# Rescheduling the query-split, second-norm and router stages over the sixteen sub-steps of the attention pipeline

A Trainium2 kernel in raw Bass, reviewed for correctness before it was run.

## The reference

~~~python
import numpy as np
import jax
import jax.numpy as jnp
def _softmax(x, axis=-1):
    return jax.nn.softmax(x, axis=axis)
def _gelu(x):
    return jax.nn.gelu(x, approximate=True)
def _silu(x):
    return jax.nn.silu(x)
def _sigmoid(x):
    return jax.nn.sigmoid(x)
def _layernorm(x, axis=-1, eps=1e-05):
    m = jnp.mean(x, axis=axis, keepdims=True)
    v = jnp.var(x, axis=axis, keepdims=True)
    return (x - m) / jnp.sqrt(v + eps)
def _scatter_add(tgt, idx, src, axis=0):
    return tgt.at[idx].add(src)
def _segment_sum(src, seg, n):
    return jax.ops.segment_sum(src, seg, n)
kernel_name = 'mk_flamingo_gated_d1_seqx_r8_fb990f'
def setup_inputs(seed: int=0):
    np.random.seed(seed)
    _w = jnp.asarray
    def _rec_inputs():
        import jax
        import jax.numpy as jnp
        _rk = jax.random.key(seed)
        x = 7.22e-05 + 1 * jax.random.normal(jax.random.fold_in(_rk, 1), (32, 64, 256), jnp.float32)
        _lenS = 64 - jax.random.randint(jax.random.fold_in(_rk, 7), (32,), 0, max(1, 64 // 4) + 1, jnp.int32)
        _lenS2 = 64 - jax.random.randint(jax.random.fold_in(_rk, 8), (32,), 0, max(1, 64 // 4) + 1, jnp.int32)
        _ctx_2048P = jax.random.normal(jax.random.fold_in(_rk, 11), (32, 16, 256), jnp.float32)
        _ctx_2048c = jax.random.dirichlet(jax.random.fold_in(_rk, 511), 0.3 * jnp.ones((16,), jnp.float32), (32, 64))
        _ctx_2048t = jnp.einsum('bsk,bkd->bsd', _ctx_2048c, _ctx_2048P)
        _ctx_2048t = _ctx_2048t * jax.lax.rsqrt(jnp.mean(jnp.square(_ctx_2048t)) + 1e-12) * 0.953939
        ctx_2048 = 4.13588e-05 + 0.999923 * (_ctx_2048t + 0.3 * jax.random.normal(jax.random.fold_in(_rk, 611), (32, 64, 256), jnp.float32))
        _g = jax.random.normal(jax.random.fold_in(_rk, 9001), (2, 1), jnp.float32)
        _g = jnp.sign(_g) * jnp.maximum(jnp.abs(_g), 1.0) + (_g == 0) * 1.0
        g_xattn = _g[0]
        g_ffn = _g[1]
        return (x, ctx_2048, g_xattn, g_ffn)
    x, ctx_2048, g_xattn, g_ffn = _rec_inputs()
    def _L0_xattn_setup():
        import jax, jax.numpy as jnp
        import numpy as np
        N_HEAD = 8
        key = jax.random.key(seed)
        k1, k2, k3 = jax.random.split(key, 3)
        B, D, L = (4, 128, 256)
        q = jax.random.normal(k1, (B, D, L), dtype=jnp.float32)
        k = jax.random.normal(k2, (B, D, L), dtype=jnp.float32)
        v = jax.random.normal(k3, (B, D, L), dtype=jnp.float32)
        gamma = jnp.ones((), dtype=jnp.float32)
        return {'q': q, 'k': k, 'v': v, 'gamma': gamma}
    _L0_xattn_all = _L0_xattn_setup()
    _L0_xattn_in = {k: v for k, v in _L0_xattn_all.items() if k in ('gamma',)}
    del _L0_xattn_all
    def _L0_ffn_setup():
        import jax, jax.numpy as jnp
        import numpy as np
        ALPHA = 1.702
        LIMIT = 7.0
        TOP_K = 4
        B, S, H = (1, 128, 256)
        E, D = (16, 256)
        key = jax.random.key(seed)
        ks = jax.random.split(key, 7)
        s = 0.02
        return {'hidden_states': jax.random.normal(ks[0], (B, S, H), dtype=jnp.float32), 'router_weight': jax.random.normal(ks[1], (E, H), dtype=jnp.float32) * s, 'router_bias': jax.random.normal(ks[2], (E,), dtype=jnp.float32) * s, 'gate_up_proj': jax.random.normal(ks[3], (E, H, 2 * D), dtype=jnp.float32) * s, 'gate_up_proj_bias': jax.random.normal(ks[4], (E, 2 * D), dtype=jnp.float32) * s, 'down_proj': jax.random.normal(ks[5], (E, D, H), dtype=jnp.float32) * s, 'down_proj_bias': jax.random.normal(ks[6], (E, H), dtype=jnp.float32) * s}
    _L0_ffn_all = _L0_ffn_setup()
    _L0_ffn_in = {k: v for k, v in _L0_ffn_all.items() if k in ('router_weight', 'router_bias', 'gate_up_proj', 'gate_up_proj_bias', 'down_proj', 'down_proj_bias')}
    del _L0_ffn_all
    return {'x': x, 'ctx_2048': ctx_2048, 'g_xattn': g_xattn, 'g_ffn': g_ffn, 'L0_xattn_gamma': _L0_xattn_in['gamma'], 'L0_ffn_router_weight': _L0_ffn_in['router_weight'], 'L0_ffn_router_bias': _L0_ffn_in['router_bias'], 'L0_ffn_gate_up_proj': _L0_ffn_in['gate_up_proj'], 'L0_ffn_gate_up_proj_bias': _L0_ffn_in['gate_up_proj_bias'], 'L0_ffn_down_proj': _L0_ffn_in['down_proj'], 'L0_ffn_down_proj_bias': _L0_ffn_in['down_proj_bias']}
def reference(x, ctx_2048, g_xattn, g_ffn, L0_xattn_gamma, L0_ffn_router_weight, L0_ffn_router_bias, L0_ffn_gate_up_proj, L0_ffn_gate_up_proj_bias, L0_ffn_down_proj, L0_ffn_down_proj_bias):
    import jax
    import jax.numpy as jnp
    def _L0_xattn_ref(q, k, v, gamma):
        import jax, jax.numpy as jnp
        import numpy as np
        N_HEAD = 8
        B, Dq, Lq = q.shape
        Dv, Lk = (v.shape[-2], v.shape[-1])
        h = N_HEAD
        dq = Dq // h
        dv = Dv // h
        qh = q.reshape(B, h, dq, Lq)
        kh = k.reshape(B, h, dq, Lk)
        vh = v.reshape(B, h, dv, Lk)
        scale = 1.0 / jnp.sqrt(jnp.asarray(dq, dtype=q.dtype))
        qk = jnp.einsum('bhdq,bhdl->bhql', qh, kh) * scale
        sm = jax.nn.softmax(qk, axis=-1)
        ret = jnp.einsum('bhql,bhdl->bhdq', sm, vh)
        ret = ret.reshape(B, Dv, Lq)
        return gamma * ret
    def _L0_ffn_ref(hidden_states, router_weight, router_bias, gate_up_proj, gate_up_proj_bias, down_proj, down_proj_bias):
        import jax, jax.numpy as jnp
        import numpy as np
        ALPHA = 1.702
        LIMIT = 7.0
        TOP_K = 4
        B, S, H = (1, 128, 256)
        E, D = (16, 256)
        batch, seq, hdim = hidden_states.shape
        x = hidden_states.reshape(-1, hdim)
        T = x.shape[0]
        logits = x @ router_weight.T + router_bias
        top_val, top_idx = jax.lax.top_k(logits, TOP_K)
        top_val = jax.nn.softmax(top_val, axis=-1)
        router_scores = jnp.zeros_like(logits).at[jnp.arange(T)[:, None], top_idx].set(top_val)
        gate_up = jnp.einsum('th,ehd->etd', x, gate_up_proj) + gate_up_proj_bias[:, None, :]
        gate = gate_up[..., ::2]
        up = gate_up[..., 1::2]
        gate = jnp.minimum(gate, LIMIT)
        up = jnp.clip(up, -LIMIT, LIMIT)
        glu = gate * jax.nn.sigmoid(gate * ALPHA)
        out = jnp.einsum('etd,edh->eth', (up + 1.0) * glu, down_proj) + down_proj_bias[:, None, :]
        out = out * router_scores.T[:, :, None]
        out = out.sum(axis=0)
        return out.reshape(batch, seq, hdim)
    x = x + jnp.tanh(g_xattn[0]) * _L0_xattn_ref(_layernorm(x, axis=-1), ctx_2048, ctx_2048, L0_xattn_gamma)
    x = x + jnp.tanh(g_ffn[0]) * _L0_ffn_ref(_layernorm(x, axis=-1), L0_ffn_router_weight, L0_ffn_router_bias, L0_ffn_gate_up_proj, L0_ffn_gate_up_proj_bias, L0_ffn_down_proj, L0_ffn_down_proj_bias)
    return x
_drawn_inputs = setup_inputs
def setup_inputs(seed=0):
    import zlib
    import numpy as np
    out = dict(_drawn_inputs(seed))
    spreads = {}
    factors = {'L0_ffn_router_weight': 2.862,
     'L0_ffn_router_bias': 25.836,
     'L0_ffn_gate_up_proj_bias': 34.473,
     'L0_ffn_down_proj_bias': 7.615}
    for name, (base, spread) in spreads.items():
        noise = np.random.default_rng([zlib.crc32(name.encode()), seed]).standard_normal(out[name].shape)
        drawn = base * np.exp(spread * noise) if base else spread * noise
        out[name] = jnp.asarray(drawn.astype(out[name].dtype))
    for name, factor in factors.items():
        out[name] = (out[name] * factor).astype(out[name].dtype)
    return out
~~~

## The kernel before

This version passed the check below.

Parts that the change does not touch are left out, as marked.

~~~python
from contextlib import ExitStack
import concourse.bass as bass
from concourse import mybir
F32 = mybir.dt.float32
BF16 = mybir.dt.bfloat16
U32 = mybir.dt.uint32
I32 = mybir.dt.int32
ALU = mybir.AluOpType
ACT = mybir.ActivationFunctionType
AX = mybir.AxisListType
IndexOnAxis = bass.IndirectOffsetOnAxis
P = 128
EPS = 1e-5
ALPHA = 1.702
LIMIT = 7.0
HEADS = 8
TOPK = 4
MROW = 96
MB_PARTS = 3
def flamingo_gated_kernel(nc, x, ctx_in, g_xattn, g_ffn, gamma, router_w, router_b,
                          gate_up, gate_up_b, down, down_b, out):
    NB, CH, L = x.shape
    DH = CH // HEADS
    E, H, F2 = gate_up.shape
    D = F2 // 2
    TOK = NB * CH
    NT = TOK // P
    PAIRS = 2 * HEADS
    HC = H // P
    SCALE = float(DH) ** -0.5
    NPROD = 6
    STK = NPROD * DH
    REGION = P + TOK
    ROWS = E * REGION + P
    YSLOTS = 12
    PW = H + E
    MT = (TOK * TOPK - E) // P + E
    MWORDS = (MT + 5) // 4
    SKIP = 2 * TOK * TOPK
# ... lines 40 to 43 left out
    stacks = nc.dram_tensor("stacks", [NT, 2 * NPROD, P, L], BF16, kind="Internal").ap()
    att_raw = nc.dram_tensor("att_raw", [NB * 2, P, L], F32, kind="Internal").ap()
    rden_dram = nc.dram_tensor("rden_dram", [NB * HEADS, L], F32, kind="Internal").ap()
    xd = nc.dram_tensor("xd", [ROWS, PW], F32, kind="Internal").ap()
    yd = nc.dram_tensor("yd", [TOPK * TOK, H], F32, kind="Internal").ap()
    with ExitStack() as stack:
        def sb(name, shape, dt):
            return stack.enter_context(nc.sbuf_tensor(name, shape, dt))
        def sem(name):
            return stack.enter_context(nc.semaphore(name))
        bank = [stack.enter_context(nc.psum_tensor(f"bank{i}", [P, 512], F32)) for i in range(8)]
        S1, ST = bank[0:2], bank[2:4]
        PV, MVB, HB, RB = bank[4:8]
        GU, XTB, ATB, YB = bank[0:2], bank[2], bank[3], bank[4:6]
# ... lines 58 to 154 left out
        S = {n: sem(n) for n in names}
# ... lines 156 to 178 left out
        LAST = NT + 5
# ... lines 180 to 220 left out
        def _(sp):
# ... lines 222 to 245 left out
            def body(s):
                t = None if s.loop else 2 * s.half + s.odd
                if s.on(3):
                    u, uh, r = s.tile(3)
# ... lines 250 to 253 left out
                if s.on(0):
                    stack_read(s, *s.tile(0), 1)
# ... lines 256 to 258 left out
                if s.on(-2) and (s.loop or t > -2):
                    u, uh, r = s.tile(-2)
# ... lines 261 to 265 left out
                if s.on(-1):
                    u, uh, r = s.tile(-1)
# ... lines 268 to 278 left out
                if s.on(3):
                    u, uh, r = s.tile(3)
# ... lines 281 to 286 left out
                if s.on(2):
                    u, uh, r = s.tile(2)
# ... lines 289 to 299 left out
                if s.on(-1):
                    if t == -1:
                        sp.wait_ge(S["stacks_set"], 2)
                    stack_read(s, *s.tile(-1), 0)
                if t == NT:
                    bias_load(bias_dn, down_b, 0)
                if s.on(0):
                    expert = s.tile(0)[0]
                    if s.on(0) and (s.loop or expert > 0):
                        sp.wait_ge(S["m_T_copied"], 2 * expert + 1)
                        settle(sp)
# ... lines 311 to 352 left out
        def _(pool):
# ... lines 354 to 391 left out
            def max_parts(s, b):
                n = 2 * s.tile(0)[0] + b
# ... lines 394 to 402 left out
                nc.gpsimd.tensor_tensor(mpart[:, b, 2], mrem[:, b], mpart[:, b, 1], ALU.subtract).then_inc(S["mpart_ready"], 1)
            def scatter_rows(s, choices):
                u, uh, r = s.tile(5)
                pool.wait_ge(S["route2"], u + 1)
                settle(pool)
                for k in choices:
                    nc.gpsimd.indirect_dma_start(out=xd, out_offset=IndexOnAxis(slots[:, r, k:k + 1], 0),
                                                 in_=pay[:, r], in_offset=None).then_inc(sc_out[r], 16)
            def body(s):
                t = None if s.loop else 2 * s.half + s.odd
                tail = not s.loop and t > NT
                if t == -1:
                    constants()
                if s.on(1):
                    max_parts(s, -1)
                if s.on(4):
                    u, uh, r = s.tile(4)
                    rstd(rs2, mv2, u, r, S["var2"], S["rstd2_link"], S["rstd2"])
                if s.on(5):
                    scatter_rows(s, range(TOPK) if tail else (0,))
                if s.on(-2):
                    u, uh, r = s.tile(-2)
                    pool.wait_ge(S["k1_ready"], u + 1)
                    nc.gpsimd.tensor_tensor(kr[:], cs[:, r], parts[:, r, K1], ALU.subtract).then_inc(S["kr_ready"], 1)
                    rstd(rs1, mv1, u, r, S["var1"], S["rstd1_link"], S["rstd1"])
                if s.on(0):
                    max_parts(s, 0)
                if s.on(3):
                    u, uh, r = s.tile(3)
                    pool.wait_ge(nat_in[r], 32 * (uh + 1))
                    pool.wait_ge(rdb_in, 16 * (u + 1))
                    link = chain(pool, S["x1_link"], 1, u)
                    link(nc.gpsimd.tensor_tensor(nat[:, r], nat[:, r], rdb[:], ALU.mult))
                    nc.gpsimd.tensor_tensor(xs[:, u], xs[:, u], nat[:, r], ALU.add).then_inc(S["x1_ready"], 1)
                if s.on(-2):
                    u, uh, r = s.tile(-2)
                    pool.wait_ge(S["q1_ready"], u + 1)
                    nc.gpsimd.tensor_tensor(qf[:], qf[:], parts[:, r, Q1], ALU.subtract).then_inc(S["rem_ready"], 1)
                if s.on(5) and not tail:
                    scatter_rows(s, (1,))
                if s.on(-2):
                    u, uh, r = s.tile(-2)
                    pool.wait_ge(S["k2_ready"], u + 1)
                    nc.gpsimd.tensor_tensor(parts[:, r, K3], kr[:], parts[:, r, K2], ALU.subtract)
                    pool.wait_ge(S["q2_ready"], u + 1)
                    nc.gpsimd.tensor_tensor(parts[:, r, Q3], qf[:], parts[:, r, Q2], ALU.subtract).then_inc(S["split_ready"], 1)
                if s.on(5) and not tail:
                    scatter_rows(s, (2, 3))
            steps(pool, body)
            def scatter(quarter, r):
                i, iq, slot, on = etile(quarter, r, 2)
                if on:
                    pool.wait_ge(S["y_copied"], i + 1)
                    settle(pool)
                    nc.gpsimd.indirect_dma_start(out=yd, out_offset=IndexOnAxis(idxc[:, slot:slot + 1], 0),
                                                 in_=ysb[:, slot], in_offset=None, bounds_check=TOPK * TOK - 1,
                                                 oob_is_err=False).then_inc(y_out[slot], 16)
            chunk_loop(pool, scatter)
        @block.scalar
        def _(act_e):
            def body(s):
                if not s.loop and 2 * s.half + s.odd == -1:
                    act_e.wait_ge(S["small_in"], 80)
                    nc.scalar.activation(gates[:, 0:2], gates[:, 0:2], ACT.Tanh).then_inc(S["gates_ready"], 1)
                if not s.loop and 2 * s.half + s.odd == 0:
                    act_e.wait_ge(S["wr_T"], 1)
                    nc.scalar.copy(wr[:], HB[:, 0:HC * E].rearrange("p (c e) -> p c e", c=HC)).then_inc(S["wr_ready"], 1)
                for b in range(2):
                    for j in range(HEADS):
                        if s.on(1):
                            u = s.tile(1)[0]
                            n = PAIRS * u + HEADS * b + j
                            act_e.wait_ge(S["scores_T"], n + 1)
                            wait(act_e, s, S["pv_ready"], 2 * (2 * u + b - 1) + j // 4 + 1)
                            nc.scalar.activation(prob[:, j], ST[j % 2][:], ACT.Exp, scale=SCALE).then_inc(S["exp_ready"], 1)
                        at = HEADS * b + j
                        if s.on(-2):
                            u, uh, r = s.tile(-2)
                            if at == 5:
                                act_e.wait_ge(cs_in[r], 16 * (uh + 1))
                                wait(act_e, s, parts_out[r], 48 * uh)
                                wait(act_e, s, S["split_ready"], u)
                                nc.scalar.copy(parts[:, r, K1], cs[:, r]).then_inc(S["k1_ready"], 1)
                            if at == 9:
                                act_e.wait_ge(S["rstd1"], u + 1)
                                wait(act_e, s, S["split_ready"], u)
                                nc.scalar.activation(qf[:], xs[:, u], ACT.Identity, scale=rs1[:, r, 1:2],
                                                     bias=rs1[:, r, 2:3]).then_inc(S["q_ready"], 1)
                            if at == 10:
                                act_e.wait_ge(S["q_ready"], u + 1)
                                nc.scalar.copy(parts[:, r, Q1], qf[:]).then_inc(S["q1_ready"], 1)
                            if at == 9:
                                act_e.wait_ge(S["kr_ready"], u + 1)
                                nc.scalar.copy(parts[:, r, K2], kr[:]).then_inc(S["k2_ready"], 1)
                            if at == 13:
                                act_e.wait_ge(S["rem_ready"], u + 1)
                                nc.scalar.copy(parts[:, r, Q2], qf[:]).then_inc(S["q2_ready"], 1)
                        if at == 4 and s.on(4):
                            u, uh, r = s.tile(4)
                            act_e.wait_ge(S["rstd2"], u + 1)
                            wait(act_e, s, sc_out[r], 16 * TOPK * uh)
                            nc.scalar.activation(pay[:, r, 0:H], xs[:, u], ACT.Identity, scale=rs2[:, r, 1:2],
                                                 bias=rs2[:, r, 2:3]).then_inc(S["h_ready"], 1)
                        if at == 8 and s.on(0):
                            t, th, r = s.tile(0)
                            act_e.wait_ge(S["v_T"], t + 1)
                            wait(act_e, s, S["pv_ready"], 4 * (t - 1))
                            nc.scalar.copy(vt[:, r, :, :, 0:DH],
                                           HB[:, 0:2 * P].rearrange("p (c j v) -> p c j v", c=2, j=PAIRS)).then_inc(S["v_T_copied"], 1)
                        if j == 3 and (s.on(0) if b else s.on(1)):
                            n = 2 * s.tile(0)[0] + b - 1
                            rm = (b - 1) % 2
                            slot = (2 * s.odd + b - 1) % 4
                            act_e.wait_ge(S["m_T"], n + 1)
                            wait(act_e, s, mrow_in[(slot - 2) % 4], 16 * ((s.half if 2 * s.odd + b - 1 >= 0 else s.half - 1) + (1 if slot >= 2 else 0)))
                            nc.scalar.copy(mT[:, rm], MVB[0:MB_PARTS * PAIRS, 0:P // 2].bitcast(BF16)).then_inc(S["m_T_copied"], 1)
                        if j == 3 and (s.on(1) if b else s.on(2)):
                            n = 2 * s.tile(0)[0] + b - 3
                            act_e.wait_ge(S["pv_ready"], 2 * (n + 1))
                            wait(act_e, s, o_out, 16 * n)
                            nc.scalar.copy(osb[:], PV[:]).then_inc(S["o_copied"], 1)
                        if j == 4:
                            if s.on(0) if b else s.on(1):
                                n = 2 * s.tile(0)[0] + b - 1
                                slot = (2 * s.odd + b - 1) % 4
                                act_e.wait_ge(S["m_T_copied"], n + 1)
                                act_e.dma_start(stk[MROW:MROW + MB_PARTS, slot, 0], mT[:, (b - 1) % 2]).then_inc(mrow_in[slot], 16)
                            if s.on(1) if b else s.on(2):
                                n = 2 * s.tile(0)[0] + b - 3
                                act_e.wait_ge(S["o_copied"], n + 1)
                                act_e.dma_start(att_raw[bass.ds(2 * n, 2)].rearrange("a p l -> p a l"),
                                                osb[:].rearrange("p (a l) -> p a l", a=2)).then_inc(o_out, 16)
                        if at == 7 and s.on(4):
                            u = s.tile(4)[0]
                            act_e.wait_ge(S["h_T"], u + 1)
                            wait(act_e, s, S["logits"], u)
                            nc.scalar.copy(hT[:], HB[:, 2 * P:4 * P].rearrange("p (c q) -> p c q", c=HC)).then_inc(S["h_T_copied"], 1)
            steps(act_e, body)
            act_e.wait_ge(S["wts_link"], 1)
            nc.scalar.activation(wts[:], wts[:], ACT.Exp).then_inc(S["exp_w"], 1)
            def expert_act(quarter, r):
                i, iq, slot, on = etile(quarter, r, -1)
                if on:
                    act_e.wait_ge(S["x_T"], i + 1)
                    if not isinstance(i, int) or i >= 2:
                        act_e.wait_ge(S["gu_ready"], i - 1)
                    nc.scalar.copy(xT[:, slot % 2], XTB[:, 0:H]).then_inc(S["x_T_copied"], 1)
                i, iq, slot, on = etile(quarter, r, 0)
                if on:
                    act_e.wait_ge(S["gate_ready"], i + 1)
                    if not isinstance(i, int) or i >= 2:
                        act_e.wait_ge(S["act_ready"], i - 1)
                    nc.scalar.activation(glu[:, slot % 2], gub[:, slot % 2, :, 0], ACT.Sigmoid, scale=ALPHA).then_inc(S["sig_ready"], 1)
                i, iq, slot, on = etile(quarter, r, 1)
                if on:
                    act_e.wait_ge(S["act_T"], i + 1)
                    if not isinstance(i, int) or i >= 2:
                        act_e.wait_ge(S["y_ready"], i - 1)
                    nc.scalar.copy(actT[:, slot % 2], ATB[:, 0:D]).then_inc(S["act_T_copied"], 1)
            chunk_loop(act_e, expert_act)
        @block.vector
        def _(dve):
            nc.vector.memset(PV[:], 0.0)
            def route(s, at):
                u, uh, r = s.tile(4)
                if s.on(4):
                    done = 10 * u
                    if at == 10:
                        dve.wait_ge(S["logits"], u + 1)
                        nc.vector.tensor_tensor(lg[:], RB[:, 0:E], br[:], ALU.add).then_inc(S["route_link"], 1)
                    if at == 11:
                        dve.wait_ge(S["route_link"], done + 1)
                        settle(dve)
                        nc.vector.max(best[:], lg[:]).then_inc(S["route_link"], 1)
                    if at == 12:
                        dve.wait_ge(S["route_link"], done + 2)
                        nc.vector.tensor_copy(top[:, bass.ds(u, 1)], best[:].unsqueeze(1))
                        nc.vector.max_index(tidx[:], best[:], lg[:]).then_inc(S["route_link"], 1)
                        dve.wait_ge(S["route_link"], done + 3)
                        nc.vector.tensor_copy(tidf[:], tidx[:, 0:TOPK]).then_inc(S["route_link"], 1)
                    if at == 13:
                        dve.wait_ge(S["route_link"], done + 4)
                        nc.vector.tensor_tensor(hot[:], e_iota, tidf[:].unsqueeze(2).to_broadcast([P, TOPK, E]),
                                                ALU.is_equal).then_inc(S["route_link"], 1)
                    if at == 14:
                        dve.wait_ge(S["route_link"], done + 5)
                        with nc.allow_low_precision("counts up to 16"):
                            nc.vector.tensor_reduce(pick[:, r], hot[:].rearrange("p k e -> p e k"), AX.X, ALU.add).then_inc(S["route_link"], 1)
                        nc.vector.tensor_tensor(tmp[:], hot[:], k_base, ALU.mult).then_inc(S["route_link"], 1)
                    if at == 15:
                        dve.wait_ge(S["route_link"], done + 7)
                        nc.vector.tensor_tensor(seen[:, 1 - r], seen[:, r], pick[:, r], ALU.add).then_inc(S["route1"], 1)
                        nc.vector.tensor_reduce(dst[:], tmp[:].rearrange("p k e -> p e k"), AX.X, ALU.add).then_inc(S["route_link"], 1)
                u, uh, r = s.tile(5)
                if s.on(5):
                    done = 10 * u + 8
                    if at == 0:
                        dve.wait_ge(S["route_link"], done)
                        settle(dve)
                        nc.vector.tensor_scalar(pay[:, r, H:PW].bitcast(U32), dst[:], tok_f[:, bass.ds(u, 1)], None, ALU.add)
                    if at == 2:
                        dve.wait_ge(S["ranks"], u + 1)
                        nc.vector.tensor_tensor(slot_base[:], RB[:, E:2 * E], e_region, ALU.add).then_inc(S["route_link"], 1)
                    if at == 3:
                        dve.wait_ge(S["route_link"], done + 1)
                        nc.vector.tensor_tensor(tmp[:], hot[:], slot_base[:].unsqueeze(1).to_broadcast([P, TOPK, E]),
                                                ALU.mult).then_inc(S["route_link"], 1)
                    if at == 4:
                        dve.wait_ge(S["route_link"], done + 2)
                        with nc.allow_low_precision("whole numbers under 2 ** 24"):
                            nc.vector.tensor_reduce(slots[:, r], tmp[:], AX.X, ALU.add).then_inc(S["route2"], 1)
            def body(s):
                if not s.loop and 2 * s.half + s.odd == -1:
                    nc.vector.memset(stk[:, :, 1].bitcast(U32), 0xBF80BF80).then_inc(S["stacks_set"], 1)
                if not s.loop and 2 * s.half + s.odd == 1:
                    dve.wait_ge(S["consts"], 1)
                    dve.wait_ge(S["gates_ready"], 1)
                    nc.vector.tensor_tensor(gates[:, 2:3], gates[:, 0:1], gates[:, 2:3], ALU.mult).then_inc(S["gates_ready"], 1)
                    dve.wait_ge(S["gates_ready"], 2)
                for at in range(PAIRS):
                    b, j = divmod(at, HEADS)
                    if s.on(0):
                        t = s.tile(0)[0]
                        dve.wait_ge(S["scores"], PAIRS * t + at + 1)
                        if j == 0:
                            wait(dve, s, S["mpart_ready"], 2 * t + b - 1)
                        nc.vector.tensor_reduce(mx[:, b, 2 * j:2 * j + 2], S1[j % 2][:].rearrange("p (c l) -> p c l", c=2),
                                                AX.X, ALU.max).then_inc(S["max_ready"], 1)
                    if s.on(4) and at == 0:
                        u, uh, r = s.tile(4)
                        dve.wait_ge(S["x1_ready"], u + 1)
                        nc.vector.bn_stats(st2[:], xs[:, u]).then_inc(S["stats2_link"], 1)
                    if s.on(4) and at == 1:
                        u, uh, r = s.tile(4)
                        dve.wait_ge(S["stats2_link"], u + 1)
                        settle(dve)
                        nc.vector.bn_aggr(mv2[:, r], st2[:]).then_inc(S["stats2"], 1)
                    if s.on(-2) and at == 5:
                        u, uh, r = s.tile(-2)
                        if s.loop or u >= 4:
                            dve.wait_ge(S["x_in_late"], 16 * (NT - 4))
                        elif u >= 2:
                            dve.wait_ge(S["x_in_next"], 32)
                        else:
                            dve.wait_ge(S["x_in"], 32)
                        nc.vector.bn_stats(st1[:], xs[:, u]).then_inc(S["stats1_link"], 1)
                    if s.on(-2) and at == 6:
                        u, uh, r = s.tile(-2)
                        dve.wait_ge(S["stats1_link"], u + 1)
                        settle(dve)
                        nc.vector.bn_aggr(mv1[:, r], st1[:]).then_inc(S["stats1"], 1)
                    if s.on(4) and at == 2:
                        u, uh, r = s.tile(4)
                        dve.wait_ge(S["stats2"], u + 1)
                        nc.vector.tensor_scalar(rs2[:, r, 0:1], mv2[:, r, 1:2], EPS, None, ALU.add).then_inc(S["var2"], 1)
                    if s.on(-2) and at == 7:
                        u, uh, r = s.tile(-2)
                        dve.wait_ge(S["stats1"], u + 1)
                        nc.vector.tensor_scalar(rs1[:, r, 0:1], mv1[:, r, 1:2], EPS, None, ALU.add).then_inc(S["var1"], 1)
                    if s.on(2) and at == 13:
                        u, uh, r = s.tile(2)
                        dve.wait_ge(nat_in[r], 32 * (uh + 1))
                        wait(dve, s, S["rd_out"], 16 * (u - 1))
                        nc.vector.reciprocal(rden[:, r], den[:, r]).then_inc(S["pow_link"], 1)
                    if s.on(2) and at == 14:
                        u, uh, r = s.tile(2)
                        dve.wait_ge(S["pow_link"], u + 1)
                        nc.vector.tensor_scalar(rden[:, r], rden[:, r], gates[:, 2:3], None, ALU.mult).then_inc(S["rden_ready"], 1)
# ... lines 671 to 739 left out
                    if not isinstance(i, int) or i >= 2:
                        dve.wait_ge(S["act_T"], i - 1)
                    nc.vector.scalar_tensor_tensor(act[:, slot % 2], up, 1.0, glu[:, slot % 2], ALU.add, ALU.mult).then_inc(S["act_ready"], 1)
            chunk_loop(dve, expert_dve)
            for u in range(0, NT, 2):
                for k in range(TOPK):
                    for v in (u, u + 1):
                        if k == 0:
                            dve.wait_ge(yk_in[v % YSLOTS], 16 * (v // YSLOTS + 1))
                        else:
                            dve.wait_ge(S["sum_link"], 3 * u + 2 * (k - 1) + (v - u) + 1)
                        ins = nc.vector.scalar_tensor_tensor(xs[:, v], yk[:, v % YSLOTS, k], wts[:, v, k:k + 1],
                                                             xs[:, v], ALU.mult, ALU.add)
                        ins.then_inc(S["sum_link"] if k < TOPK - 1 else S["fin_ready"], 1)
        @block.tensor
        def _(pe):
            pe.wait_ge(S["consts"], 1)
            pe.wait_ge(S["small_in"], 80)
            for c in range(HC):
                ins = nc.tensor.transpose(HB[:, c * E:(c + 1) * E], wr_nat[:, c * P:(c + 1) * P], ident[0:E, 0:E])
            ins.then_inc(S["wr_T"], 1)
            pe.wait_ge(S["wr_ready"], 1)
            def value_product(s, n, lag, b, quad, c):
                u, uh, r = s.tile(lag)
                if c == 0:
                    pe.wait_ge(S["exp_ready"], HEADS * n + 4 * quad + 4)
                    if quad == 0:
                        wait(pe, s, S["o_copied"], n)
                        pe.wait_ge(S["v_T_copied"], u + 1)
                for jj in range(4):
                    j = 4 * quad + jj
                    ins = nc.tensor.matmul(PV[32 * jj:32 * jj + 2 * DH, quad * L:(quad + 1) * L],
                                           vt[:, r, c, HEADS * b + j], prob[:, j, c * L:(c + 1) * L],
                                           start=(c == 0), stop=(c == 1))
                if c == 1:
                    ins.then_inc(S["pv_ready"], 1)
            def body(s):
                t = s.tile(0)[0]
                for at in range(PAIRS):
                    b, j = divmod(at, HEADS)
                    if s.on(1):
                        u, uh, r = s.tile(1)
                        slot = 2 * r + b
                        n = PAIRS * u + at
                        if j == 0:
                            pe.wait_ge(mrow_in[slot], 16 * (uh + 1))
                        wait(pe, s, S["exp_ready"], n - 1)
                        for c in range(2):
                            ins = nc.tensor.matmul(ST[j % 2][:, c * L:(c + 1) * L],
                                                   stk[:, slot, 1, j, c * P:(c + 1) * P],
                                                   stk[:, slot, 0, j], start=True, stop=True)
                        ins.then_inc(S["scores_T"], 1)
                    if s.on(0):
                        t, th, r = s.tile(0)
                        slot = 2 * r + b
                        if j == 0:
                            pe.wait_ge(stk_in[slot], 16 * (th + 1))
                        wait(pe, s, S["max_ready"], PAIRS * t + at - 1)
                        for c in range(2):
                            ins = nc.tensor.matmul(S1[j % 2][:, c * L:(c + 1) * L],
                                                   stk[0:MROW, slot, 0, j, c * P:(c + 1) * P],
                                                   stk[0:MROW, slot, 1, j], start=True, stop=True)
                        ins.then_inc(S["scores"], 1)
                    if at == 0 and s.on(5):
                        u, uh, r = s.tile(5)
                        pe.wait_ge(S["route1"], u + 1)
                        nc.tensor.matmul(RB[:, E:2 * E], before[:], pick[:, r], start=True, stop=False)
                        nc.tensor.matmul(RB[:, E:2 * E], ones[:], seen[:, r], start=False, stop=True).then_inc(S["ranks"], 1)
                    if at == 4 and s.on(0):
                        t, th, r = s.tile(0)
                        pe.wait_ge(cv_in[r], 16 * (th + 1))
                        wait(pe, s, S["v_T_copied"], t)
                        for c in range(2):
                            ins = nc.tensor.transpose(HB[:, c * P:(c + 1) * P], cv[:, r, c * P:(c + 1) * P], ident[:])
                        ins.then_inc(S["v_T"], 1)
                    if j == 3 and (s.on(0) if b else s.on(1)):
                        n = 2 * t + b - 1
                        pe.wait_ge(S["mpart_ready"], n + 1)
                        wait(pe, s, S["m_T_copied"], n)
                        settle(pe)
                        nc.tensor.transpose(MVB[0:MB_PARTS * PAIRS, 0:P // 2].bitcast(BF16),
                                            mpart[:, (b - 1) % 2].rearrange("p s j -> p (s j)"),
                                            identb[:]).then_inc(S["m_T"], 1)
                    if at == 6 and s.on(4):
                        u, uh, r = s.tile(4)
                        pe.wait_ge(S["h_ready"], u + 1)
                        wait(pe, s, S["h_T_copied"], u)
                        for c in range(HC):
                            ins = nc.tensor.transpose(HB[:, (2 + c) * P:(3 + c) * P], pay[:, r, c * P:(c + 1) * P], ident[:])
                        ins.then_inc(S["h_T"], 1)
                    if at == 9 and s.on(4):
                        u = s.tile(4)[0]
                        pe.wait_ge(S["h_T_copied"], u + 1)
                        wait(pe, s, S["route1"], u)
                        wait(pe, s, S["route_link"], 10 * u - 1)
                        for c in range(HC):
                            ins = nc.tensor.matmul(RB[:, 0:E], hT[:, c], wr[:, c], start=(c == 0), stop=(c == HC - 1))
                        ins.then_inc(S["logits"], 1)
                    if j in (1, 2):
                        lag = 1 if b else 2
                        if s.on(lag):
                            value_product(s, 2 * t + b - 3, lag, (b - 3) % 2, 1, j - 1)
                    if j in (5, 6) and s.on(1):
                        value_product(s, 2 * t + b - 2, 1, b, 0, j - 5)
            steps(pe, body)
            pe.wait_ge(S["route2"], NT)
            nc.tensor.matmul(RB[:, 0:E], ones[:], seen[:, NT % 2], start=True, stop=True).then_inc(S["counts"], 1)
            pe.wait_ge(S["tile_rows_T"], 1)
            nc.tensor.transpose(MVB[0:1, 0:MT], ntab[0:MT, 2:3], ident[0:MT, 0:MT])
            nc.tensor.transpose(MVB[0:1, P:P + MT], ntab[0:MT, 3:4], ident[0:MT, 0:MT]).then_inc(S["tile_rows_T"], 1)
            pe.wait_ge(S["table_ready"], 1)
            pe.wait_ge(S["w_in"], 32 * E)
            turn = {}
            def expert_pe(quarter, r):
                if r == 0:
                    turn["expert"] = experts_of(pe, quarter)
                i, iq, slot, on = etile(quarter, r, 0)
                if on:
                    e = turn["expert"](r)
                    pe.wait_ge(S["x_T_copied"], i + 1)
                    if not isinstance(i, int) or i >= 2:
                        pe.wait_ge(S["gate_ready"], i - 1)
                    for c in range(HC):
                        ins = nc.tensor.matmul(GU[slot % 2][:], xT[:, slot % 2, c * P:(c + 1) * P], wgu[:, e, c],
                                               start=(c == 0), stop=(c == HC - 1))
                    ins.then_inc(S["gu_ready"], 1)
                i, iq, slot, on = etile(quarter, r, -1)
                if on:
                    pe.wait_ge(xt_in[slot], 16 * (iq + 1))
                    if not isinstance(i, int) or i >= 1:
                        pe.wait_ge(S["x_T_copied"], i)
                    for c in range(HC):
                        ins = nc.tensor.transpose(XTB[:, c * P:(c + 1) * P], xt[:, slot, c * P:(c + 1) * P], ident[:])
                    ins.then_inc(S["x_T"], 1)
                i, iq, slot, on = etile(quarter, r, 2)
                if on:
                    e = turn["expert"](r - 2)
                    pe.wait_ge(S["act_T_copied"], i + 1)
                    if not isinstance(i, int) or i >= 2:
                        pe.wait_ge(S["y_copied"], i - 1)
                    for c in range(HC):
                        ins = nc.tensor.matmul(YB[slot % 2][:, 0:H], actT[:, slot % 2, c * P:(c + 1) * P], wdn[:, e, c],
                                               start=(c == 0), stop=(c == HC - 1))
                    ins.then_inc(S["y_ready"], 1)
                i, iq, slot, on = etile(quarter, r, 1)
                if on:
                    pe.wait_ge(S["act_ready"], i + 1)
                    if not isinstance(i, int) or i >= 1:
                        pe.wait_ge(S["act_T_copied"], i)
                    for c in range(HC):
                        ins = nc.tensor.transpose(ATB[:, c * P:(c + 1) * P], act[:, slot % 2, c * P:(c + 1) * P], ident[:])
                    ins.then_inc(S["act_T"], 1)
            chunk_loop(pe, expert_pe)
_INS = ["x", "ctx_2048", "g_xattn", "g_ffn", "L0_xattn_gamma", "L0_ffn_router_weight", "L0_ffn_router_bias",
        "L0_ffn_gate_up_proj", "L0_ffn_gate_up_proj_bias", "L0_ffn_down_proj", "L0_ffn_down_proj_bias"]
def kernel(**inputs):
    import numpy as np
    import concourse.bacc as bacc
    from concourse.bass_utils import run_bass_kernel_spmd
    nc = bacc.Bacc("TRN2", target_bir_lowering=False, num_devices=1)
    arrays, args = {}, []
    for name in _INS:
        a = np.ascontiguousarray(inputs[name])
        if a.ndim == 0:
            a = a.reshape(1, 1)
        arrays[f"in_{name}"] = a
        args.append(nc.dram_tensor(f"in_{name}", a.shape, mybir.dt.from_np(a.dtype), kind="ExternalInput").ap())
    out = nc.dram_tensor("out_x", inputs["x"].shape, F32, kind="ExternalOutput").ap()
    flamingo_gated_kernel(nc, *args, out)
    r = run_bass_kernel_spmd(nc, [arrays], core_ids=[0])
    return r.results[0]["out_x"]
~~~

## The change

The change moves side work in the software pipeline to later sub-steps, so that ScalarE, TensorE and VectorE meet their inputs with less stalling between the score, max and exp operations. The query normalisation and its bf16 split move two sub-steps later on ScalarE, as does the second layernorm's output with its transpose, evacuation and logits product. The router's VectorE chain follows one sub-step later, with its last two groups sharing sub-step 15. Semaphores and wait values stay as they were; only the positions change.

~~~diff
--- before.py
+++ after.py
@@ -482,23 +482,23 @@
                                 act_e.wait_ge(cs_in[r], 16 * (uh + 1))
                                 wait(act_e, s, parts_out[r], 48 * uh)
                                 wait(act_e, s, S["split_ready"], u)
                                 nc.scalar.copy(parts[:, r, K1], cs[:, r]).then_inc(S["k1_ready"], 1)
-                            if at == 9:
+                            if at == 11:
                                 act_e.wait_ge(S["rstd1"], u + 1)
                                 wait(act_e, s, S["split_ready"], u)
                                 nc.scalar.activation(qf[:], xs[:, u], ACT.Identity, scale=rs1[:, r, 1:2],
                                                      bias=rs1[:, r, 2:3]).then_inc(S["q_ready"], 1)
-                            if at == 10:
+                            if at == 12:
                                 act_e.wait_ge(S["q_ready"], u + 1)
                                 nc.scalar.copy(parts[:, r, Q1], qf[:]).then_inc(S["q1_ready"], 1)
                             if at == 9:
                                 act_e.wait_ge(S["kr_ready"], u + 1)
                                 nc.scalar.copy(parts[:, r, K2], kr[:]).then_inc(S["k2_ready"], 1)
-                            if at == 13:
+                            if at == 15:
                                 act_e.wait_ge(S["rem_ready"], u + 1)
                                 nc.scalar.copy(parts[:, r, Q2], qf[:]).then_inc(S["q2_ready"], 1)
-                        if at == 4 and s.on(4):
+                        if at == 6 and s.on(4):
                             u, uh, r = s.tile(4)
                             act_e.wait_ge(S["rstd2"], u + 1)
                             wait(act_e, s, sc_out[r], 16 * TOPK * uh)
                             nc.scalar.activation(pay[:, r, 0:H], xs[:, u], ACT.Identity, scale=rs2[:, r, 1:2],
@@ -531,9 +531,9 @@
                                 n = 2 * s.tile(0)[0] + b - 3
                                 act_e.wait_ge(S["o_copied"], n + 1)
                                 act_e.dma_start(att_raw[bass.ds(2 * n, 2)].rearrange("a p l -> p a l"),
                                                 osb[:].rearrange("p (a l) -> p a l", a=2)).then_inc(o_out, 16)
-                        if at == 7 and s.on(4):
+                        if at == 9 and s.on(4):
                             u = s.tile(4)[0]
                             act_e.wait_ge(S["h_T"], u + 1)
                             wait(act_e, s, S["logits"], u)
                             nc.scalar.copy(hT[:], HB[:, 2 * P:4 * P].rearrange("p (c q) -> p c q", c=HC)).then_inc(S["h_T_copied"], 1)
@@ -566,26 +566,26 @@
             def route(s, at):
                 u, uh, r = s.tile(4)
                 if s.on(4):
                     done = 10 * u
-                    if at == 10:
+                    if at == 11:
                         dve.wait_ge(S["logits"], u + 1)
                         nc.vector.tensor_tensor(lg[:], RB[:, 0:E], br[:], ALU.add).then_inc(S["route_link"], 1)
-                    if at == 11:
+                    if at == 12:
                         dve.wait_ge(S["route_link"], done + 1)
                         settle(dve)
                         nc.vector.max(best[:], lg[:]).then_inc(S["route_link"], 1)
-                    if at == 12:
+                    if at == 13:
                         dve.wait_ge(S["route_link"], done + 2)
                         nc.vector.tensor_copy(top[:, bass.ds(u, 1)], best[:].unsqueeze(1))
                         nc.vector.max_index(tidx[:], best[:], lg[:]).then_inc(S["route_link"], 1)
                         dve.wait_ge(S["route_link"], done + 3)
                         nc.vector.tensor_copy(tidf[:], tidx[:, 0:TOPK]).then_inc(S["route_link"], 1)
-                    if at == 13:
+                    if at == 14:
                         dve.wait_ge(S["route_link"], done + 4)
                         nc.vector.tensor_tensor(hot[:], e_iota, tidf[:].unsqueeze(2).to_broadcast([P, TOPK, E]),
                                                 ALU.is_equal).then_inc(S["route_link"], 1)
-                    if at == 14:
+                    if at == 15:
                         dve.wait_ge(S["route_link"], done + 5)
                         with nc.allow_low_precision("counts up to 16"):
                             nc.vector.tensor_reduce(pick[:, r], hot[:].rearrange("p k e -> p e k"), AX.X, ALU.add).then_inc(S["route_link"], 1)
                         nc.vector.tensor_tensor(tmp[:], hot[:], k_base, ALU.mult).then_inc(S["route_link"], 1)
@@ -819,16 +819,16 @@
                         settle(pe)
                         nc.tensor.transpose(MVB[0:MB_PARTS * PAIRS, 0:P // 2].bitcast(BF16),
                                             mpart[:, (b - 1) % 2].rearrange("p s j -> p (s j)"),
                                             identb[:]).then_inc(S["m_T"], 1)
-                    if at == 6 and s.on(4):
+                    if at == 8 and s.on(4):
                         u, uh, r = s.tile(4)
                         pe.wait_ge(S["h_ready"], u + 1)
                         wait(pe, s, S["h_T_copied"], u)
                         for c in range(HC):
                             ins = nc.tensor.transpose(HB[:, (2 + c) * P:(3 + c) * P], pay[:, r, c * P:(c + 1) * P], ident[:])
                         ins.then_inc(S["h_T"], 1)
-                    if at == 9 and s.on(4):
+                    if at == 11 and s.on(4):
                         u = s.tile(4)[0]
                         pe.wait_ge(S["h_T_copied"], u + 1)
                         wait(pe, s, S["route1"], u)
                         wait(pe, s, S["route_link"], 10 * u - 1)
~~~

## The check

The check is the build for the chip, then a run in the instruction-level simulator with its race detector on. The run must end, and the outputs must be finite and agree with the reference within bounds. The ways it can end:

A. it passes
B. a data race: two accesses to the same memory (SBUF, PSUM or DRAM) that nothing orders, a PSUM bank conflict among them
C. a semaphore race: a wait that different increments can meet, or an increment or clear that is not ordered with a wait and can change what the wait sees
D. deadlock or hang: instructions wait on each other for ever, whether the build finds the cycle, the simulator stops, or the run times out
E. NaN or inf turns up in an output or on the way
F. wrong values: finite, but they differ from the reference by more than the check allows
G. a read of memory that was never written or still holds another tile's data, or an access out of bounds
H. the build refuses the kernel: no space, an operand or instruction that the hardware rules do not allow, or a check of the builder such as low-precision accumulation
I. the chip stops the program with an error

## The review, before the run

**Query split (tile −2).** ScalarE now runs K1 at 5, K2 at 9, `qf` at 11, Q1 at 12 and Q2 at 15. GpSimd does kr, `rstd1`, `max_parts(s, 0)`, x1, the remainder (`q1_ready`), then K3 and Q3 (`k2_ready`, `q2_ready`). K2 waits only on `kr_ready`, which precedes everything GpSimd needs from Q1. `qf` is single, and its rewrite waits for `split_ready` ≥ u. Safe.

**Deadlock.** TensorE at 11 first does the `m_T` transpose, which needs `max_parts(s, 0)`; that sits before the `q1_ready` wait on GpSimd. The logits product then waits for `h_T_copied` from ScalarE at 9, which needs `h_T` from TensorE at 8, which needs `h_ready` from ScalarE at 6. VectorE waits for logits at 11, after its own max 11. TensorE's `max_ready` waits up to 11 reach back two sub-steps, so they need at most max 9. In the visible streams every edge points backwards. SP's omitted lines store parts one step later.

**Router counts.** `route_link` still gets ten increments per tile in the same order. At 15 the pick/tmp block stands before the seen/dst block, which waits for `done + 7`. `tmp`, `hot`, `pick` and `seen` keep their order.

**Bank RB.** The logits write columns 0:E while VectorE may read E:2E. `wait(pe, s, S["route_link"], 10 * u - 1)` orders the previous `slot_base` read before it. The next ranks product waits for `route1`, which follows the `lg` read. Safe.

**`pay` and `hT`.** `pay` waits for `rstd2` and `sc_out[r]`; `hT` waits for `logits` ≥ u. Safe.

**Bank HB, the least trusted place.** Two streams share this 2 KiB bank. Columns 0:2P take the v transposes (TensorE at 4) and are read by ScalarE at 8. Columns 2P:4P take the h transposes and are read into `hT`. Both cover all 128 partitions, hence every quadrant.

Before, the h transposes ran at TensorE 6 and ScalarE's `hT` copy at 7 waited for `h_T`. The v copy at 8 followed in ScalarE's stream, so it came after the h transposes. That wait separated the v read from the h write.

Now the h transposes are at TensorE 8 and the `hT` copy is at ScalarE 9, behind the v copy at 8. The v copy waits only for `act_e.wait_ge(S["v_T"], t + 1)`, set by TensorE at 4, and for an old `pv_ready`. ScalarE's exp 8 needs `scores_T` 8, which TensorE issues before the h transposes, so it gives no order.

In the other direction, the h transposes wait for `h_ready` (ScalarE at 6) and `h_T_copied` ≥ u, the previous tile. TensorE's `scores_T` 8 needs `exp_ready` ≥ 16(t−1)+7, which is exp 6. `value_product` asks only `v_T_copied` ≥ t, while this copy makes it t+1. Nothing puts the copy before the transposes.

With NT = 16, tiles 0 and −4 are both active for t = 4 to 15, so twelve steps have the unordered pair. The columns are disjoint, but the Trainium skill's PSUM page says TensorE writing and ScalarE reading one bank and quadrant at once is a collision even at disjoint columns. The values need not be wrong under a lucky schedule; the missing order is a fault for the race detector.

The following v transpose is safe: TensorE passes the `h_T_copied` wait at 11 first.

**Shapes, build, numerics.** No operand, dtype or allocation changes, and no new read of unwritten memory.

The repair is to move the v copy after the `hT` copy, or to make the h transposes wait for `v_T_copied` ≥ t+1 while tile 0 is active, with a check that ScalarE reaches that copy without needing `h_T`.

Chances: A 9%, B 82%, C 2%, D 4%, E 0.5%, F 1%, G 0.5%, H 0.5%, I 0.5%.

Forecast: B

## The result

The version failed with a data race.

~~~text
PsumBankConflict: PSUM bank conflict (core 0): Activation READ(bank6) and the earlier PE WRITE(bank6) both use PSUM bank 6, partitions 0-31, and nothing orders them: the earlier instruction is PE instruction #386 and engine Activation is only synchronized with PE instructions through #382. Two engines may not access one 2048-byte PSUM bank within the same 32-partition quadrant at the same time, reads included and whether or not their bytes overlap (here partitions 0-127 on PE and 0-127 on Activation): the bank is one single-ported RAM per partition and the hardware does not arbitrate. On trn2 the NEFF runs to completion and NRT reports TRAINIUM_NC_ERROR_TYPE_PSUM_COLLISION (NRT_EXEC_COMPLETED_WITH_ERR, code 1004), a colliding read can return corrupted data and a colliding Activation or DVE write is mostly dropped; measured for every pairing of a PE write, an Activation read or write and a DVE read or write in one block, clean across quadrants and across banks. Order the two with a semaphore wait, or put them on different banks. (neuron-cc's scheduler fences such pairs, in a pass concourse does not run; Tile serializes the accesses to each PSUM bank.)
Prior Instruction I-5304 :  PE Matmult out=[dt.float32@bank6_set+384:[[512, 128], [1, 128]]] in=[dt.float32@ident_set:[[128, 128], [1, 128]], dt.float32@pay_set+128:[[544, 128], [1, 128]]] start_tensor_calc=True stop_tensor_calc=True is_transpose=True tile_size=(128, 128) tile_position=(0, 0)  update:S[h_T]++1
Current Instruction I-2096 : ACT TensorCopy wait:S[pv_ready]>=12 out=[dt.float32@work_set+4096:[[7680, 128], [16, 32], [1, 8]]] in=[dt.float32@bank6_set:[[512, 128], [1, 256]]]  update:S[v_T_copied]++1
~~~

## The repair

A later version passed the same check. Against the failing version:

~~~diff
--- before.py
+++ after.py
@@ -497,19 +497,19 @@
                             if at == 15:
                                 act_e.wait_ge(S["rem_ready"], u + 1)
                                 nc.scalar.copy(parts[:, r, Q2], qf[:]).then_inc(S["q2_ready"], 1)
                         if at == 6 and s.on(4):
                             u, uh, r = s.tile(4)
                             act_e.wait_ge(S["rstd2"], u + 1)
                             wait(act_e, s, sc_out[r], 16 * TOPK * uh)
                             nc.scalar.activation(pay[:, r, 0:H], xs[:, u], ACT.Identity, scale=rs2[:, r, 1:2],
                                                  bias=rs2[:, r, 2:3]).then_inc(S["h_ready"], 1)
-                        if at == 8 and s.on(0):
+                        if at == 6 and s.on(0):
                             t, th, r = s.tile(0)
                             act_e.wait_ge(S["v_T"], t + 1)
                             wait(act_e, s, S["pv_ready"], 4 * (t - 1))
                             nc.scalar.copy(vt[:, r, :, :, 0:DH],
                                            HB[:, 0:2 * P].rearrange("p (c j v) -> p c j v", c=2, j=PAIRS)).then_inc(S["v_T_copied"], 1)
                         if j == 3 and (s.on(0) if b else s.on(1)):
                             n = 2 * s.tile(0)[0] + b - 1
                             rm = (b - 1) % 2
                             slot = (2 * s.odd + b - 1) % 4
@@ -818,18 +818,19 @@
                         wait(pe, s, S["m_T_copied"], n)
                         settle(pe)
                         nc.tensor.transpose(MVB[0:MB_PARTS * PAIRS, 0:P // 2].bitcast(BF16),
                                             mpart[:, (b - 1) % 2].rearrange("p s j -> p (s j)"),
                                             identb[:]).then_inc(S["m_T"], 1)
                     if at == 8 and s.on(4):
                         u, uh, r = s.tile(4)
                         pe.wait_ge(S["h_ready"], u + 1)
                         wait(pe, s, S["h_T_copied"], u)
+                        pe.wait_ge(S["v_T_copied"], min(t + 1, NT) if not s.loop else t + 1)
                         for c in range(HC):
                             ins = nc.tensor.transpose(HB[:, (2 + c) * P:(3 + c) * P], pay[:, r, c * P:(c + 1) * P], ident[:])
                         ins.then_inc(S["h_T"], 1)
                     if at == 11 and s.on(4):
                         u = s.tile(4)[0]
                         pe.wait_ge(S["h_T_copied"], u + 1)
                         wait(pe, s, S["route1"], u)
                         wait(pe, s, S["route_link"], 10 * u - 1)
                         for c in range(HC):
~~~

## Which parts matter

Each of these was run through the same check:

- only the part of the repair at lines 506 to 506 (from `if at == 8 and s.on(0):`) of the failing version: failed with a data race ("PsumBankConflict: PSUM bank conflict (core 0): PE WRITE(bank6) and the earlier Activation READ(bank6) both use PSUM bank 6, partitions 0-31, and nothing orders them: the earlier instruction is Activation instruction #122 and engine PE is only synchronized with Activation instructions through #121. Two engines may not access one 2048-byte PSUM bank within the same 32-partition quadrant at the same time, reads included and whether or not their bytes overlap (here partitions 0-127 on Activation and 0-127 on PE): the bank is one single-ported RAM per partiti")
- only the part of the repair at lines 827 to 827 (from `for c in range(HC):`) of the failing version: passed the check

## Why

The fault is in PSUM bank 6, which is `HB` (`PV, MVB, HB, RB = bank[4:8]`). Columns 0:2P hold the transposed context. TensorE writes them at sub-step 4, and ScalarE copies them into `vt` at `if at == 8 and s.on(0):`. Columns 2P:4P take the h transposes, which ScalarE copies into `hT`. Both use all 128 partitions, so they share every quadrant.

Before the change, the h transposes stood at TensorE sub-step 6 and the `hT` copy at ScalarE sub-step 7. That copy does `act_e.wait_ge(S["h_T"], u + 1)`. The v copy at 8 came later in the same stream, so it inherited the order after the h transposes.

The change moves the transposes to `if at == 8 and s.on(4):` and the `hT` copy to `if at == 9 and s.on(4):`, behind the v copy. The v copy itself waits only for `v_T` and for `pv_ready` at `4 * (t - 1)`.

The message shows `wait:S[pv_ready]>=12`, so t = 4. This is the first step in which `s.on(4)` (u = 0) and `s.on(0)` both hold. The earlier access is at `bank6_set+384`, the second h transpose.

TensorE's order at sub-step 8 is two `ST` matmuls, two `S1` matmuls and two h transposes. Counted once each, PE #382 is the second `ST` matmul, which increments `scores_T`, and #386 is the second h transpose. ScalarE's exp 8 had waited for that `scores_T`; this is the "synchronized with PE instructions through #382" of the message.

In the other direction nothing held either. The h transposes waited for `h_ready`, from the `pay` activation at ScalarE sub-step 6, and for the previous tile's `h_T_copied`. `v_T_copied` was asked for only up to t.

The cure is the added line `pe.wait_ge(S["v_T_copied"], min(t + 1, NT) if not s.loop else t + 1)`. Alone it passed the check. It puts this step's v read before this step's h writes by a real semaphore order, so it does not merely silence the checker. The `min` covers the drain steps after tile NT − 1, when no further v copy comes.

The wait makes no cycle. On TensorE it stands at sub-step 8, after that sub-step's `ST` matmuls. On ScalarE the v copy stands before the `hT` copy, so reaching it needs `v_T` from sub-step 4, `pv_ready`, `m_T` and `scores_T` from earlier TensorE code, and not this step's `h_T`.

Moving the v copy to sub-step 6 is not needed, and alone it failed. There the v copy stands directly after the `pay` activation that increments `h_ready`. TensorE's wait on `h_ready` therefore covers the instruction before the copy and not the copy. That matches "the earlier instruction is Activation instruction #122 and engine PE is only synchronized with Activation instructions through #121". With the wait present the move only places the copy earlier in ScalarE's stream; no timing is shown.

The moved `qf`, Q1, Q2 and router positions have nothing to do with the race: the repair leaves them as they are. The runs do not show how often the two accesses would overlap in time, nor test the remaining steps of the failing version.

## On a chip

It can do harm on a chip: the Trainium skill's page "PSUM — Partial Sum Buffer" says that a TensorE write and a ScalarE read of one bank and quadrant at the same time, even at disjoint columns, raise `PSUM_COLLISION`, and that the read mostly returns wrong data. Here that can put wrong values into `vt`, with the run ending in status 1004. It needs the two to overlap in time, and no timing shown settles how often they do.

## The review in hindsight

The review was right about letter, bank and pair. The deciding step was to ask what had ordered the two users of `HB` before the change. It then saw that the `hT` copy now stands "behind the v copy at 8", and closed both directions with numbers. Its remark that exp 8's `scores_T` comes before the h transposes is the limit that the message reports as PE #382.

Of its two proposed repairs, the wait for `v_T_copied` ≥ t+1 while tile 0 is active is in effect the line that passed alone. The other, placing the v copy after the `hT` copy, would restore the old order but was not run.

## What to carry to other kernels

When an instruction moves past another in an engine's stream, list every order that the later one inherited from the waits of the earlier one; semaphore counts can stay right while such an order vanishes. Do this per PSUM bank and quadrant rather than per column range, since two engines at disjoint columns of one bank and quadrant still collide. Moving the reader earlier is no order by itself: here the copy stood one instruction after the increment that TensorE waited for, and the check failed again until the writer waited for the reader's own semaphore.
